# A change to a kernel

A Trainium2 kernel in raw Bass. Each change is traced through the code before it is run; then its result is given, and at the end why.

## The inputs

From the reference program:

~~~python
kernel_name = 'mk_decoder_preln_d1_seqx_r8_c6dde1'
~~~

The reference program's inputs, by name, type and shape:

~~~text
x: float32 [32, 64, 256]
ctx_1024: float32 [32, 64, 128]
fside_BxSx2_0: float32 [32, 64, 2]
L0_attn_Wq: float32 [256, 2048]
L0_attn_bq: float32 [2048]
L0_attn_Wk: float32 [256, 128]
L0_attn_bk: float32 [128]
L0_attn_Wv: float32 [256, 128]
L0_attn_bv: float32 [128]
L0_attn_Wo: float32 [2048, 256]
L0_attn_bo: float32 [256]
L0_xattn_Wq: float32 [256, 256]
L0_xattn_Wkv: float32 [128, 512]
L0_xattn_Wout: float32 [256, 256]
L0_xattn_bout: float32 [256]
L0_ffn_gate_w: float32 [16, 256]
L0_ffn_expert_up_w: float32 [16, 352, 256]
L0_ffn_expert_down_w: float32 [16, 256, 176]
L0_ffn_shared_up_w: float32 [704, 256]
L0_ffn_shared_down_w: float32 [256, 352]
~~~

## The kernel

This version passes the check below. Parts that the changes do not touch are left out, as marked.

~~~python
from contextlib import ExitStack
import concourse.bass as bass
from concourse import mybir
ALU = mybir.AluOpType
ACT = mybir.ActivationFunctionType
AX = mybir.AxisListType
F32 = mybir.dt.float32
BF16 = mybir.dt.bfloat16
I32 = mybir.dt.int32
U32 = mybir.dt.uint32
P = 128
D = 256
C2 = D // P
SEQ = 64
TOK = 2048
T = TOK // P
HEADS, HD = 32, 8
CTX = 128
E, TOPK, GROUPS, TOPG = 16, 4, 4, 2
INTER = 176
HALF_I = INTER // 2
SI = 352
SC = (SI + P - 1) // P
SIP = SC * P
REGION = TOK + P
ROW = D + 1 + E
PAD_TILE = E * REGION
# ... lines 28 to 34 stand in the diff
ASCALE = 1.0 / 128.0
TWO_PI_HI = 6.28125
TWO_PI_LO = 6.283185307179586 - 6.28125
ROUND = 1.5 * 2.0 ** 23
PI_IN = 3.1415925
AHEAD = 3
def decoder_kernel(nc, x, ctxT, pos, wk, wv, bk, bv, wo, bo, xwq, xwk, xwv, xwout, xbout, gate, upw, downw,
                   supw, sdownw, identity, identity_b, head_mask, inject_rows, before, rope_freq, region_base, iota_e,
                   token_ids, pad_rows, tile_ids, ones_f, ones_b, out):
    with ExitStack() as ctx:
        def sb(name, shape, dt=F32):
            return ctx.enter_context(nc.sbuf_tensor(name, shape, dt))
        def sem(name):
            return ctx.enter_context(nc.semaphore(name))
        routed = nc.dram_tensor("routed", [PAD_TILE + P, ROW], F32).ap()
        acc = [nc.dram_tensor(f"acc{k}", [ACC, D], F32).ap() for k in range(2)]
        scores = ctx.enter_context(nc.psum_tensor("scores", [P, 2048], F32))
        B4, B5, B6, B7 = (ctx.enter_context(nc.psum_tensor(f"bank{k}", [P, 512], F32)) for k in range(4, 8))
        SB = [scores[:, 512 * k:512 * k + 512] for k in range(4)]
        ident = sb("ident", [P, P])
# ... lines 55 to 60 left out
        freq = sb("freq", [P, 2])
# ... lines 62 to 65 left out
        pad = sb("pad", [P, ROW])
# ... lines 67 to 74 left out
        xwk_s = sb("xwk_s", [P, 2, D])
# ... lines 76 to 83 left out
        xres = sb("xres", [P, T, D])
        xn3T_all = sb("xn3T_all", [P, T, D])
        cosT = sb("cosT", [P, TOK])
        sinT = sb("sinT", [P, TOK])
        prob = sb("prob", [P, 2048])
        probT = sb("probT", [P, 16, P])
        ctxK = sb("ctxK", [P, P])
# ... lines 91 to 104 left out
        sum1 = sb("sum1", [P, 1])
# ... lines 106 to 167 left out
        tabT = sb("tabT", [1, 2, P], I32)
        kblk_flat = kblk[:].rearrange("p f b h k -> p (f b h k)")
        sg, saT = kblk_flat[:, 0:SIP], kblk_flat[:, SIP:2 * SIP]
        y = [cosT[:, D * k:D * k + D] for k in range(RING)]
        xg = [(sinT[:], probT[:].rearrange("p c q -> p (c q)"))[k % 2][:, ROW * (k // 2):ROW * (k // 2) + ROW] for k in range(RING)]
        xgT = xn1T
        sil = xn1[:, 0:INTER]
        act_ = xn2[:, 0:INTER]
        aT = xn2T[0:HALF_I, :].rearrange("p (c q) -> p c q", c=2)
        spare = {(eng.engine, k): eng.alloc_register(f"spare{k}") for eng in (nc.vector, nc.gpsimd, nc.tensor) for k in range(3)}
# ... lines 178 to 198 stand in the diff
            if isinstance(count, int):
                return count
            eng.reg_add(spare[eng.engine, k], count, 0)
            return spare[eng.engine, k]
        def past_wait(eng):
            eng.wait_ge(S["zero_set"], 5)
        def fin_part(k, q):
            place = ((cosT[:], sinT[:]), (prob[:], probT[:].rearrange("p c q -> p (c q)")))[k // 2][q]
            return place.rearrange("p (t d) -> p t d", d=D)[:, FT * (k % 2):FT * (k % 2) + FT, :]
        def first(t):
            return isinstance(t, int) and t == 0
        def drain(n, k):
            return isinstance(n, int) and n == T - 1 + k
        def more(n):
            return not isinstance(n, int) or n + 1 < T
        def loop1(eng, body):
            for n in range(AHEAD + 1):
                body(n, lambda k, n=n: k <= n)
            with eng.Fori(AHEAD + 1, T - 1) as n:
                body(n, lambda k: True)
            for n in range(T - 1, T + AHEAD):
                body(n, lambda k, n=n: n - k < T)
        posb = xn3T_all[:, 0:8, :].rearrange("p t d -> p (t d)")
        angle = xn3T_all[:, 8:16, :].rearrange("p t d -> p (t d)")
# ... lines 223 to 229 stand in the diff
            sp.dma_start(bk_s[:], bk.rearrange("(p a) -> p a", a=1)).then_inc(S["w1_in"], 16)
            sp.dma_start(bv_s[:], bv.rearrange("(p a) -> p a", a=1)).then_inc(S["w1_in"], 16)
            sp.dma_start(bo_s[:], bo.partition_broadcast(P)).then_inc(S["w1_in"], 16)
            sp.dma_start(hmask[:], head_mask).then_inc(S["w1_in"], 16)
            sp.dma_start(xwk_s[:], xwk.rearrange("v p n -> p v n")).then_inc(S["w1_in"], 16)
            sp.dma_start(prob[:].rearrange("p (h n) -> p h n", n=D),
                          wo.rearrange("(h d) n -> d h n", d=P)[:, 0:8, :]).then_inc(S["wo_in"], 16)
            sp.dma_start(probT[:].rearrange("p c q -> p (c q)").rearrange("p (h n) -> p h n", n=D),
                          wo.rearrange("(h d) n -> d h n", d=P)[:, 8:16, :]).then_inc(S["wo_in"], 16)
# ... lines 239 to 245 stand in the diff
            sp.dma_start(xwout_s[:], xwout.rearrange("(c p) n -> p c n", p=P)).then_inc(S["xw_in"], 16)
            sp.dma_start(gate_s[:], gate.rearrange("(c p) n -> p c n", p=P)).then_inc(S["xw_in"], 16)
            sp.dma_start(sup_s[:], supw).then_inc(S["sw_in"], 16)
            sp.dma_start(sdown_s[:], sdownw.rearrange("(c p) n -> p c n", p=P)).then_inc(S["sw_in"], 16)
            def step(n, live):
                if live(0):
                    if not first(n):
                        sp.wait_ge(S["kp_done"], n)
                    sp.dma_start(ctxK[:], ctxT[:, bass.ds(n * P, P)]).then_inc(S["ctxK_in"], 16)
                if live(1):
                    if not first(n - 1):
                        sp.wait_ge(S["v_done"], n - 1)
                    for hp in range(2):
                        sp.dma_start(ctxV[:, :, hp, :], ctxT[:, bass.ds((n - 1) * P, P)].rearrange("c (s k) -> c s k", s=2)) \
                            .then_inc(S["ctxV_in"], 16)
                if live(3):
                    d = n - 3
                    if first(d):
                        sp.wait_ge(S["zero_set"], 5)
                    for a in acc:
                        sp.dma_start(a[bass.ds(d * P, P), :], zeros[:]).then_inc(S["acc_zeroed"], 16)
                    sp.dma_start(up_s[:, bass.ds(d, 1), :, :].rearrange("p a c n -> p (a c n)"),
                                 upw[:, bass.ds(d, 1), :, :].rearrange("p a c n -> p (a c n)")).then_inc(S["rw_in"], 16)
                    sp.dma_start(down_s[:, bass.ds(d, 1), :, :].rearrange("p a c n -> p (a c n)"),
                                 downw[:, bass.ds(d, 1), :, :].rearrange("p a c n -> p (a c n)")).then_inc(S["rw_in"], 16)
# ... lines 271 to 298 stand in the diff
                             xres[:, FT * k:FT * (k + 1), :]).then_inc(S["out_done"], 16)
            sp.wait_ge(S["out_done"], 64)
        @block.gpsimd
        def _(pool):
            pool.memset(zeros[:], 0.0).then_inc(S["zero_set"], 1)
            pool.memset(p1[:], 0.0).then_inc(S["zero_set"], 1)
            pool.memset(mstack[:], 0.0).then_inc(S["zero_set"], 1)
            pool.memset(macc[:], 0.0).then_inc(S["zero_set"], 1)
            pool.memset(gmax[:], -1.0).then_inc(S["zero_set"], 1)
            pool.memset(vblk[:], 0.0).then_inc(S["vblk_set"], 1)
            pool.wait_ge(S["vblk_set"], 1)
            for hp in range(2):
                pool.memset(vblk[64 * hp:64 * hp + 64, :, :, hp, 8:9], 1.0).then_inc(S["vblk_set"], 1)
            pool.wait_ge(S["vblk_set"], 3)
            pool.wait_ge(S["wo_in"], 32)
            wob = prob[:]
            wob2 = probT[:].rearrange("p c q -> p (c q)")
            pool.tensor_tensor(wob, wob, wob2, op=ALU.add).then_inc(S["wosum_step"], 1)
            for k, w in enumerate((1024, 512)):
                pool.wait_ge(S["wosum_step"], k + 1)
# ... lines 319 to 325 stand in the diff
                    pool.wait_ge(S["x1_done"], t)
                pool.tensor_tensor(xbo[:], tile_of(xres, t), bo_s[:], op=ALU.add).then_inc(S["xbo_done"], 1)
            next_xbo(0)
            def step(n, live):
                a, b, c, d = n, n - 1, n - 2, n - 3
                if live(3):
                    pool.wait_ge(S["xn3T_ev"], d + 1)
                    pool.tensor_copy(tile_of(xn3T_all, d), xn3T[:]).then_inc(S["xn3T_kept"], 1)
                    held, away = hold(pool, d + 1), hold(pool, d * 16 * TOPK, 1)
                    past_wait(pool)
                    pool.wait_ge(S["xn3_done"], held)
                    if not first(d):
                        pool.wait_ge(S["scattered"], away)
                    pool.tensor_copy(xrow[:, 0:D], xn3[:]).then_inc(S["row_done"], 1)
                    pool.tensor_copy(xrow[:, D:D + 1].bitcast(I32), tokid[:, bass.ds(d, 1)]).then_inc(S["tok_done"], 1)
                if live(0):
                    pool.wait_ge(S["ks_done"], n + 1)
                    pool.tensor_tensor(kT[:], kr[:], ks[:], op=ALU.add).then_inc(S["kT_done"], 1)
                    pool.wait_ge(S["kT_done"], n + 1)
                    if not first(n):
                        pool.wait_ge(S["s_done"], 2 * n)
                    pool.tensor_tensor(kblk[:].rearrange("p f b h k -> p (f b) h k"),
                                       kT[:].rearrange("p f (b k) -> p (f b) k", k=SEQ)[:, :, None, :].to_broadcast([P, 4, 8, SEQ]),
                                       hmask[:, None, :, None].to_broadcast([P, 4, 8, SEQ]), op=ALU.mult).then_inc(S["kblk_done"], 1)
                if live(3):
                    held = hold(pool, d + 1)
                    past_wait(pool)
                    pool.wait_ge(S["row_done"], held)
                    pool.wait_ge(S["tok_done"], held)
                    pool.wait_ge(S["cw_done"], held)
                    pool.wait_ge(S["slots_done"], held)
                    for k in range(TOPK):
                        pool.indirect_dma_start(routed, bass.IndirectOffsetOnAxis(ap=sloti[:, k:k + 1], axis=0),
# ... lines 359 to 365 stand in the diff
                    if not first(b):
                        pool.wait_ge(S["x2_done"], b)
                    if first(b):
                        pool.wait_ge(S["xw_in"], 80)
                    pool.tensor_tensor(xbout1[:], tile_of(xres, b), xbout_s[:], op=ALU.add).then_inc(S["xbout_done"], 1)
            loop1(pool, step)
            pool.wait_ge(S["acc_zeroed"], 32 * (ACC // P))
            def add(t, k, seen):
                made = hold(pool, t + 1)
                before_it = None if seen is None else hold(pool, seen, 1)
                past_wait(pool)
                pool.wait_ge(S["y_done"], made)
                if before_it is not None:
                    pool.wait_ge(S[f"added{k % 2}"], before_it)
                pool.indirect_dma_start(acc[k % 2], bass.IndirectOffsetOnAxis(ap=xg[k][:, D:D + 1].bitcast(I32), axis=0),
# ... lines 381 to 389 stand in the diff
            act.dma_start(posb, pos).then_inc(S["pos_in"], 16)
            act.preload_act_table_set("natural_log_exp_and_others")
            def rsqrt(k, t):
                mv, lnv, rs, _, _ = ln[k]
                act.wait_ge(S[LN[k]["agg"]], t + 1)
                act.activation(lnv[:], mv[:, 1:2], ACT.Ln, bias=EPS).then_inc(S[LN[k]["lnv"]], 1)
                act.wait_ge(S[LN[k]["lnv"]], t + 1)
                act.activation(rs[:], lnv[:], ACT.Exp, scale=-0.5).then_inc(S[LN[k]["rs0"]], 1)
            def next_xn1T(t):
                act.wait_ge(S["xn1Tp_done"], t + 1)
                act.activation(xn1T[:], B4[:, 0:D], ACT.Copy).then_inc(S["xn1T_ev"], 1)
            def next_qkv(t):
                act.wait_ge(S["qkv1_done"], t + 1)
                act.activation(kT1[:], B4[:, 0:P], ACT.Identity, bias=bk_s[:]).then_inc(S["kT1_ev"], 1)
                act.activation(vT1[:], B4[:, P:2 * P], ACT.Identity, bias=bv_s[:]).then_inc(S["vT1_ev"], 1)
                act.activation(v1[:], B4[:, 2 * P:3 * P], ACT.Copy).then_inc(S["v1_ev"], 1)
            rsqrt(0, 0)
# ... lines 407 to 416 stand in the diff
                if h == 0 and not first(t):
                    act.wait_ge(S["tp_done"], 4 * t)
                act.activation(prob[:, 1024 * h:1024 * h + 1024], scores[:, 1024 * h:1024 * h + 1024],
                               ACT.Exp, scale=XSCALE).then_inc(S["prob_done"], 1)
            def quarter(t, q, bank):
                act.wait_ge(S["tp_done"], 4 * t + q + 1)
                act.activation(probT[:, 4 * q:4 * q + 4, :].rearrange("p c q -> p (c q)"), bank[:], ACT.Copy) \
                    .then_inc(S["tpA_ev"], 1)
            def shared_silu(t):
                act.wait_ge(S["supg_done"], t + 1)
                if not first(t):
                    act.wait_ge(S["saT_done"], t)
                act.activation(sg, SB[0][:, 0:SIP], ACT.Silu).then_inc(S["sg_done"], 1)
            def step(n, live):
                a, b, c, d = n, n - 1, n - 2, n - 3
                if live(2):
# ... lines 433 to 446 stand in the diff
                if more(n):
                    rsqrt(0, n + 1)
                if live(2):
                    quarter(c, 3, B7)
                if live(1):
                    act.wait_ge(S["xn2Tp_done"], b + 1)
                    act.activation(xn2T[:], B6[:, 0:D], ACT.Copy).then_inc(S["xn2T_ev"], 1)
                if live(0):
                    act.wait_ge(S["p1Tp_done"], a + 1)
                    act.activation(p1T[:], B5[:, 0:P], ACT.Copy).then_inc(S["p1T_ev"], 1)
                    act.wait_ge(S["oT1_done"], a + 1)
                    act.activation(oT1[:], B5[:, 0:P], ACT.Identity, bias=bv_s[:]).then_inc(S["oT1_ev"], 1)
# ... lines 459 to 461 left out
                if live(2):
                    act.wait_ge(S["o2Tp_done"], c + 1)
# ... lines 464 to 498 left out
            with act.Fori(FILL, T) as t:
                shared_silu(t)
            def transposed(k, n):
                act.wait_ge(S["xTp_done"], n)
                act.activation(xgT[:], B4[:, 0:D], ACT.Copy).then_inc(S["xgT_ev"], 1)
            def routed_tile(t, k, more):
                act.wait_ge(S["up_done"], t + 1)
                act.activation(sil, SB[0][:, 0:INTER], ACT.Silu).then_inc(S["sil_done"], 1)
                if more:
                    transposed(k, t + 2)
                act.wait_ge(S["aTp_done"], t + 1)
                act.activation(aT.rearrange("p c q -> p (c q)"), SB[2][0:HALF_I, 0:2 * P], ACT.Copy).then_inc(S["aT_ev"], 1)
# ... lines 511 to 521 stand in the diff
                held = hold(dve, t + 1)
                past_wait(dve)
                dve.wait_ge(S[LN[k]["bn"]], held)
                dve.bn_aggr(ln[k][0][:], st[:]).then_inc(S[LN[k]["agg"]], 1)
            def ln_stats(k, t):
                dve.bn_stats(st[:], tile_of(xres, t)).then_inc(S[LN[k]["bn"]], 1)
                ln_aggregate(k, t)
            def ln_step1(k, t):
                mv, _, rs, ntm, _ = ln[k]
                dve.wait_ge(S[LN[k]["rs0"]], t + 1)
                dve.tensor_scalar(ntm[:, 0:1], mv[:, 1:2], EPS, rs[:], ALU.add, ALU.mult).then_inc(S[LN[k]["nt"]], 1)
# ... lines 533 to 562 left out
            dve.tensor_scalar(angle, angle, PI_IN, -PI_IN, ALU.min, ALU.max).then_inc(S["angle_step"], 1)
            def quarter(t, q):
                dve.wait_ge(S["tp_done"], 4 * t + q + 1)
                dve.tensor_copy(probT[:, 4 * q:4 * q + 4, :].rearrange("p c q -> p (c q)"), B4[:]).then_inc(S["tpD_ev"], 1)
# ... lines 567 to 579 left out
                dve.tensor_scalar(prb[:], lex[:], lrs[:], None, ALU.mult).then_inc(S["r_step"], 1)
# ... lines 581 to 593 left out
                dve.tensor_copy(gidf[:], gidx[:, 0:TOPG]).then_inc(S["r_step"], 1)
# ... lines 595 to 598 left out
                dve.tensor_tensor(gm[:], ghot[:, 0, :], ghot[:, 1, :], op=ALU.add).then_inc(S["r_step"], 1)
# ... lines 600 to 604 left out
                dve.tensor_copy(eidf[:], eidx[:, 0:TOPK]).then_inc(S["eidf_done"], 1)
# ... lines 606 to 608 left out
                dve.tensor_scalar(wsum1[:], wsum[:], 1e-20, None, ALU.add).then_inc(S["r_step"], 1)
# ... lines 610 to 615 left out
                dve.tensor_reduce(self32[:], ehot[:].rearrange("p k e -> p e k"), AX.X, ALU.add).then_inc(S["r_step"], 1)
# ... lines 617 to 620 left out
                dve.tensor_copy(sel[:], self32[:]).then_inc(S["sel_done"], 1)
                dve.tensor_tensor(msel[:], msc[:], self32[:], op=ALU.mult).then_inc(S["msel_done"], 1)
# ... lines 623 to 630 left out
                dve.tensor_scalar(xrow[:, D + 1:ROW], msel[:], wrec[:], None, ALU.mult).then_inc(S["cw_done"], 1)
# ... lines 632 to 640 left out
                dve.tensor_copy(sloti[:], slotf[:]).then_inc(S["slots_done"], 1)
# ... lines 642 to 646 left out
                dve.tensor_tensor(saT, sg, SB[1][:, 0:SIP], op=ALU.mult).then_inc(S["saT_done"], 1)
            def shared_sum(t):
                dve.wait_ge(S["sdn_done"], t + 1)
                dve.tensor_tensor(tile_of(xres, t), SB[2][:, 0:D], tile_of(xres, t), op=ALU.add).then_inc(S["xs_done"], 1)
            def step(n, live):
# ... lines 652 to 654 left out
                if live(0):
                    dve.wait_ge(S["s1_done"], a + 1)
                    for h in range(2):
                        r = slice(SEQ * h, SEQ * h + SEQ)
                        dve.reduce_max(mx1[r, :], B5[r, r], AX.X).then_inc(S["mx1_done"], 1)
                if live(4):
                    slots_products(n - 4)
                if live(0):
                    dve.wait_ge(S["mx1_done"], 2 * a + 2)
                    dve.tensor_scalar(nmx1[:], mx1[:], -ASCALE, None, ALU.mult).then_inc(S["nmx1_done"], 1)
                if live(3):
                    dve.wait_ge(S["gate_done"], d + 1)
                    dve.reduce_max(lmx[:], B6[:, 0:E], AX.X).then_inc(S["lmx_done"], 1)
                if live(4):
                    slots_sums(n - 4)
                if live(3):
                    dve.wait_ge(S["lmx_done"], d + 1)
                    dve.tensor_scalar(lsh[:], B6[:, 0:E], lmx[:], None, ALU.subtract).then_inc(S["lsh_done"], 1)
                if live(4):
                    slots_whole(n - 4)
                if live(2):
# ... lines 676 to 689 stand in the diff
                if live(3):
                    best_groups(d, n + 1, more(n))
                elif more(n):
                    ln_step1(0, n + 1)
                    ln_step2(0, n + 1)
                    ln_step3(0, n + 1)
                    ln_step4(0, n + 1, xn1, "xn1_done")
                if live(1):
                    dve.wait_ge(S["q_done"], b + 1)
                    rope(B6, qr, qs, b, "qs_done")
                    dve.wait_ge(S["qs_done"], b + 1)
                    dve.tensor_tensor(qT[:], qr[:], qs[:], op=ALU.add).then_inc(S["qT_done"], 1)
                if live(2):
                    dve.wait_ge(S["av_done"], c + 1)
                    av = B4[:, 0:HEADS * 9].rearrange("p (h d) -> p h d", d=9)
                    dve.reciprocal(rden[:, :, None], av[:, :, 8:9]).then_inc(S["rden_done"], 1)
                    dve.wait_ge(S["rden_done"], c + 1)
# ... lines 707 to 713 left out
                    dve.tensor_tensor(tile_of(xres, a), B7[:, 0:D], xbo[:], op=ALU.add).then_inc(S["x1_done"], 1)
# ... lines 715 to 723 left out
                    dve.tensor_tensor(tile_of(xres, c), B6[:, 0:D], xbout1[:], op=ALU.add).then_inc(S["x2_done"], 1)
# ... lines 725 to 731 left out
                    dve.bn_stats(st[:], tile_of(xres, c)).then_inc(S["bn2"], 1)
# ... lines 733 to 741 left out
                    dve.tensor_scalar(mstack[:, :, 0:8], mS[:], -1.0, None, ALU.mult).then_inc(S["mhi_done"], 1)
                if live(0):
                    ln_step1(1, a)
                if live(1):
                    dve.wait_ge(S["mhi_done"], b + 1)
                    dve.scalar_tensor_tensor(mstack[:, :, 8:16], mS[:], -1.0, mstack[:, :, 0:8], ALU.mult, ALU.subtract) \
                        .then_inc(S["mlo_done"], 1)
# ... lines 749 to 755 left out
                elif live(2):
                    if not first(c):
                        dve.wait_ge(S["row_done"], c)
                    ln_step1(2, c)
                    ln_step2(2, c)
                    ln_step3(2, c)
                    ln_step4(2, c, xn3, "xn3_done")
# ... lines 763 to 770 stand in the diff
                    ln_step3(1, a)
                if live(2):
                    dve.wait_ge(S["xn3Tp_done"], c + 1)
                    if not first(c):
                        dve.wait_ge(S["xn3T_kept"], c)
                    dve.tensor_copy(xn3T[:], B6[:, 0:D]).then_inc(S["xn3T_ev"], 1)
                if live(3):
                    dve.wait_ge(S["pre_done"], d + 1)
                    dve.tensor_tensor(slotE[:], B5[:, 0:E], base_e[:], op=ALU.add).then_inc(S["slotE_done"], 1)
                    dve.tensor_tensor(macc[:], macc[:], sel[:], op=ALU.add).then_inc(S["macc_done"], 1)
                if live(0):
                    ln_step4(1, a, xn2, "xn2_done")
# ... lines 783 to 809 left out
            dve.tensor_copy(tail_i[:], tail_f[:]).then_inc(S["tab_done"], 1)
# ... lines 811 to 825 left out
            dve.tensor_copy(tabT[:].rearrange("a b t -> a (b t)"), B5[0:1, 0:2 * P]).then_inc(S["tab_done"], 1)
            shared_product(FILL - 1)
            shared_sum(FILL - 2)
            with dve.Fori(FILL, T) as t:
                shared_product(t)
                shared_sum(t - 1)
            shared_sum(T - 1)
            dve.wait_ge(S["tab_done"], 2)
            def gated(t):
                dve.wait_ge(S["sil_done"], t + 1)
                dve.tensor_tensor(act_, sil, SB[0][:, INTER:2 * INTER], op=ALU.mult).then_inc(S["a_done"], 1)
            def weighted(t, k):
                dve.wait_ge(S["dn_done"], t + 1)
                e = dve.value_load(tabT[0:1, 1, bass.ds(t, 1)], min_val=0, max_val=E - 1)
                dve.tensor_scalar(y[k], SB[1][:, 0:D], xg[k][:, bass.ds(e + (D + 1), 1)], None, ALU.mult).then_inc(S["y_done"], 1)
            for k in range(RING):
# ... lines 842 to 862 stand in the diff
                return last
            def quarter(bank, q):
                for j in range(4):
                    cc = 4 * q + j
                    last = pe.transpose(bank[:, j * P:j * P + P], prob[:, cc * P:cc * P + P], ident[:])
                return last
            def av(c0, c1):
                for cc in range(c0, c1):
                    for s_ in range(2):
                        r = slice(SEQ * s_, SEQ * s_ + SEQ)
                        last = pe.matmul(B4[r, 18 * cc:18 * cc + 18], probT[:, cc, r],
                                         vblk[:, s_, cc, :, :].rearrange("p h d -> p (h d)"), start=True, stop=True)
                return last
            def next_xn1T(t):
                pe.wait_ge(S["xn1_done"], t + 1)
                transpose2(B4, xn1).then_inc(S["xn1Tp_done"], 1)
            def scores_of(f, r_):
                g = slice(64 * r_, 64 * r_ + 64)
                for s_ in range(2):
                    q = slice(SEQ * s_, SEQ * s_ + SEQ)
                    last = pe.matmul(SB[2 * f + r_][q, :], qT[g, f, q], kblk[g, f, s_, :, :].rearrange("p h k -> p (h k)"),
                                     start=True, stop=False, skip_group_check=True)
                return last
            def next_qkv(t):
# ... lines 887 to 890 left out
                for h in range(C2):
                    last = pe.matmul(B4[:, 2 * P:3 * P], xn1T[:, h * P:h * P + P], wv_s[:, h, :], start=h == 0, stop=h == 1)
                last.then_inc(S["qkv1_done"], 1)
            def shared_up(t):
                for v, name in ((0, "supg_done"), (1, "supu_done")):
                    if not first(t):
                        pe.wait_ge(S[("sg_done", "saT_done")[v]], t)
                    for j in range(SC):
                        for h in range(C2):
                            last = pe.matmul(SB[v][:, j * P:j * P + P], sup_s[:, h, v, j * P:j * P + P],
# ... lines 901 to 903 left out
            def shared_down(t):
# ... lines 905 to 907 left out
                for j in range(SC):
                    last = pe.matmul(SB[2][:, 0:D], saT[:, j * P:j * P + P], sdown_s[:, j, :], start=j == 0, stop=j == SC - 1)
                last.then_inc(S["sdn_done"], 1)
            def step(n, live):
# ... lines 912 to 929 left out
                if live(2):
# ... lines 931 to 934 left out
                    quarter(B7, 1).then_inc(S["tp_done"], 1)
                if live(3):
                    pe.wait_ge(S["xn3T_ev"], d + 1)
                    for h in range(C2):
                        last = pe.matmul(B6[:, 0:E], xn3T[:, h * P:h * P + P], gate_s[:, h, :], start=h == 0, stop=h == 1)
                    last.then_inc(S["gate_done"], 1)
                if live(2):
                    pe.wait_ge(S["prob_done"], 2 * c + 2)
                    pe.wait_ge(S["tpD_ev"], 2 * c + 1)
                    quarter(B4, 2).then_inc(S["tp_done"], 1)
                    pe.wait_ge(S["tpA_ev"], 2 * c + 1)
                    quarter(B7, 3).then_inc(S["tp_done"], 1)
                if drain(n, 2):
                    pe.wait_ge(S["sw_in"], 32)
                    pe.wait_ge(S["xn3T_kept"], FILL)
                    shared_up(0)
# ... lines 951 to 957 stand in the diff
                    elif not first(b):
                        pe.wait_ge(S["mT_ev"], b)
                    transpose2(B6, xn2).then_inc(S["xn2Tp_done"], 1)
                if live(2):
                    pe.wait_ge(S["tpD_ev"], 2 * c + 2)
                    pe.wait_ge(S["vblk_ev"], 2 * c + 2)
                    av(0, 8)
                if live(1):
                    pe.wait_ge(S["xn2T_ev"], b + 1)
                    for f in range(2):
                        for v in range(2):
                            o = (2 * f + v) * P
                            for h in range(C2):
                                last = pe.matmul(B6[:, o:o + P], xwq_s[:, h, v, f * P:f * P + P], xn2T[:, h * P:h * P + P],
                                                 start=h == 0, stop=h == 1)
                    last.then_inc(S["q_done"], 1)
# ... lines 974 to 1013 left out
                if live(2):
# ... lines 1015 to 1019 left out
                    for h in range(C2):
                        last = pe.matmul(B6[:, 0:D], o2T[:, h * P:h * P + P], xwout_s[:, h, :], start=h == 0, stop=h == 1)
                    last.then_inc(S["wout_done"], 1)
                if live(1):
                    scores_of(1, 0)
                    scores_of(1, 1).then_inc(S["s_done"], 1)
                if more(n):
                    if live(2):
                        pe.wait_ge(S["o2_done"], c + 1)
                    else:
                        pe.wait_ge(S["v1_ev"], a + 1)
                    next_xn1T(a + 1)
                if live(1):
                    pe.wait_ge(S["ctxV_in"], 32 * (b + 1))
                    if live(2):
                        pe.wait_ge(S["o2T_ev"], c + 1)
                    for s_ in range(2):
# ... lines 1037 to 1042 stand in the diff
                        pe.wait_ge(S["x2_done"], c + 1)
                    pe.transpose(B6[:, 0:64].bitcast(BF16), mstack[:].rearrange("p r m -> p (r m)"), identb[:]) \
# ... lines 1045 to 1058 stand in the diff
                        g = slice(32 * r_, 32 * r_ + 32)
                        last = pe.matmul(SB[r_], mT[g, :], inj[g, :], start=False, stop=True, skip_group_check=True)
                        if r_ % 2:
                            last.then_inc(S["inj_done"], 1)
                if drain(n, 2):
                    shared_up(2)
                    shared_down(1)
# ... lines 1066 to 1068 left out
                if live(2):
                    pe.wait_ge(S["xn3_done"], c + 1)
                    if live(1):
                        pe.wait_ge(S["mT_ev"], b + 1)
                    transpose2(B6, xn3).then_inc(S["xn3Tp_done"], 1)
# ... lines 1074 to 1106 left out
            def up(t, e):
                pe.wait_ge(S["xgT_ev"], t + 1)
                for h in range(C2):
                    last = pe.matmul(SB[0][:, 0:2 * INTER], xgT[:, h * P:h * P + P],
                                     up_s[:, bass.ds(e, 1), h, :].rearrange("p a n -> p (a n)"), start=h == 0, stop=h == 1)
                last.then_inc(S["up_done"], 1)
            def down(t, e):
                pe.wait_ge(S["aT_ev"], t + 1)
                if not first(t):
                    pe.wait_ge(S["y_done"], t)
                for h in range(2):
                    last = pe.matmul(SB[1][:, 0:D], aT[:, h, :], down_s[:, bass.ds(e, 1), h, :].rearrange("p a n -> p (a n)"),
                                     start=h == 0, stop=h == 1)
                last.then_inc(S["dn_done"], 1)
            def gated_T(t):
                pe.wait_ge(S["a_done"], t + 1)
                for h in range(2):
                    last = pe.transpose(SB[2][0:HALF_I, h * P:h * P + P], act_[:, h * HALF_I:h * HALF_I + HALF_I], ident[:])
                last.then_inc(S["aTp_done"], 1)
# ... lines 1126 to 1134 stand in the diff
                    if not (is_first and k == 0):
                        down(t - 1, held_expert((k - 1) % 4))
                    gated_T(t)
# ... lines 1138 to 1151 stand in the diff
    import concourse.bacc as bacc
    from concourse import mybir as mb
    from concourse.bass_utils import run_bass_kernel_spmd
    f = np.float32
    a = {k: np.asarray(v) for k, v in inputs.items()}
    def swapped(w):
        return np.stack([w, w.reshape(w.shape[0], -1, 2)[:, :, ::-1].reshape(w.shape)])
    wkv = a["L0_xattn_Wkv"]
    sup = np.zeros((D, 2, SIP), f)
    sup[:, :, :SI] = a["L0_ffn_shared_up_w"].T.reshape(D, 2, SI)
    sdown = np.zeros((SIP, D), f)
    sdown[:SI] = a["L0_ffn_shared_down_w"].T
    part = np.arange(P)
# ... lines 1165 to 1205 left out
~~~

## The check

Each version is built for the chip and then run in the instruction-level simulator with its race detector on. The run must end, and the outputs must be finite and agree with the reference within bounds. A version can fail by a data race, a semaphore race, a deadlock, NaN or inf, wrong values, a read of memory that it has not written, or a refusal by the build. The simulator fills memory that was never written with NaN and refuses most reads of bytes that still belong to an earlier tile.

## Change 1, to the kernel above

~~~diff
--- before.py
+++ after.py
@@ -28,7 +28,9 @@
 FILL = 5
 FT = T // 4
 RING = 8
-RT = -(-((TOK * TOPK + E * (P - 1)) // P) // RING) * RING
+RT = (TOK * TOPK + E * (P - 1)) // P
+RINGS = -(-RT // RING)
+LAST = RT - (RINGS - 1) * RING
 ACC = TOK + P
 EPS = 1e-5
 XSCALE = float(HD) ** -0.5
@@ -178,21 +180,21 @@
         e_of = [nc.tensor.alloc_register(f"expert{k}") for k in range(4)]
         block = ctx.enter_context(nc.Block())
         S = {name: sem(name) for name in (
-            "aT_ev aTp_done a_done abs_done acc_zeroed agg0 agg1 agg2 angle_step av_done bn0 bn1 bn2 c1_in "
-            "cnt_done cos_done ctxK_in ctxV_in cw_done dn_done eidf_done eidx_done fin_add fin_in0 fin_in1 "
-            "fin_in2 fin_in3 fin_step gate_done ident_in inj_done kT1_ev kT_done kblk_done kp_done ks_done "
-            "lex_done lmx_done lnv0 lnv1 lnv2 lsh_done mT_ev mTp_done macc_done max_done mhi_done mlo_done "
-            "msel_done mx1_done nmx1_done nt0 nt1 nt2 o2T_ev o2Tp_done o2_done oT1_done oT1_ev out_done "
-            "p1T_ev p1Tp_done p1a p1b p1n_done pad_out pads_done pos_in pr1_done pre_done prob_done qT_done "
-            "q_done qkv1_done qs_done r_step rden_done row_done rs00 rs01 rs02 rstd0 rstd1 rstd2 rsum1_done "
-            "rw_in s1_done s_done saT_done scattered sdn_done sel_done sg_done sil_done sin_done slot4_done "
-            "slotE_done slotf_done slots_done supg_done supu_done sw_in t_step tabTp_done tab_done "
-            "tcols_done tok_done tpA_ev tpD_ev tp_done up_done v1_ev vT1_ev v_done vblk_ev vblk_set w1_in "
-            "wo_in wosum_done wosum_step wout_done wrec_done ws_step x0_in x1_done x2_done xTp_done x_in "
-            "xbo_done xbout_done xgT_ev xn1T_ev xn1Tp_done xn1_done xn2T_ev xn2Tp_done xn2_done xn3T_ev "
-            "xn3T_kept xn3Tp_done xn3_done xs_done xw_in y_done zero_set ").split()}
+            "aT_ev aTp_done a_done acc_zeroed agg0 agg1 agg2 angle_step av_done bn0 bn1 bn2 c1_in cnt_done "
+            "ctxK_in ctxV_in cw_done dn_done eidf_done eidx_done fin_add fin_step gate_done inj_done kT1_ev "
+            "kT_done kblk_done kp_done ks_done lex_done lmx_done lnv0 lnv1 lnv2 lsh_done mT_ev mTp_done "
+            "macc_done max_done mhi_done mlo_done msel_done mx1_done nmx1_done nt0 nt1 nt2 o2T_ev o2Tp_done "
+            "o2_done oT1_done oT1_ev out_done p1T_ev p1Tp_done p1_done p1n_done pads_done pos_in pr1_done "
+            "pre_done prob_done qT_done q_done qkv1_done qs_done r_step rden_done row_done rs00 rs01 rs02 "
+            "rstd0 rstd1 rstd2 rsum1_done rw_in s1_done s_done saT_done scattered sdn_done sel_done sg_done "
+            "sil_done slot4_done slotE_done slotf_done slots_done supg_done supu_done sw_in t_step "
+            "tabTp_done tab_done table_step tcols_done tok_done tpA_ev tpD_ev tp_done up_done v1_ev vT1_ev "
+            "v_done vblk_ev vblk_set w1_in wo_in wosum_done wosum_step wout_done wrec_done ws_step x0_in "
+            "x1_done x2_done xTp_done xbo_done xbout_done xgT_ev xn1T_ev xn1Tp_done xn1_done xn2T_ev "
+            "xn2Tp_done xn2_done xn3T_ev xn3T_kept xn3Tp_done xn3_done xs_done xw_in y_done zero_set ").split()}
         S.update({f"xg_in{k}": sem(f"xg_in{k}") for k in range(RING)})
         S.update({f"added{k}": sem(f"added{k}") for k in range(2)})
+        S.update({f"fin{q}_in{k}": sem(f"fin{q}_in{k}") for q in range(2) for k in range(4)})
         def tile_of(buf, t):
             return buf[:, bass.ds(t, 1), :].rearrange("p a d -> p (a d)")
         def hold(eng, count, k=0):
@@ -223,7 +225,7 @@
         LN = [{what: f"{what}{k}" for what in ("bn", "agg", "lnv", "rs0", "nt", "rstd")} for k in range(3)]
         @block.sync
         def _(sp):
-            sp.dma_start(ident[:], identity).then_inc(S["ident_in"], 16)
+            sp.dma_start(ident[:], identity).then_inc(S["w1_in"], 16)
             sp.dma_start(xres[:, 0:2, :], x[0:2 * P, :].rearrange("(t p) d -> p t d", p=P)).then_inc(S["x0_in"], 16)
             sp.dma_start(wk_s[:], wk.rearrange("(c p) n -> p c n", p=P)).then_inc(S["w1_in"], 16)
             sp.dma_start(wv_s[:], wv.rearrange("(c p) n -> p c n", p=P)).then_inc(S["w1_in"], 16)
@@ -239,7 +241,7 @@
             for dst, src in ((inj, inject_rows), (tri, before), (ones, ones_b), (identb, identity_b), (onesf, ones_f),
                              (base_e, region_base), (iota, iota_e), (tokid, token_ids), (tileid, tile_ids), (pad, pad_rows)):
                 sp.dma_start(dst[:], src).then_inc(S["c1_in"], 16)
-            sp.dma_start(xres[:, 2:T, :], x[2 * P:TOK, :].rearrange("(t p) d -> p t d", p=P)).then_inc(S["x_in"], 16)
+            sp.dma_start(xres[:, 2:T, :], x[2 * P:TOK, :].rearrange("(t p) d -> p t d", p=P)).then_inc(S["c1_in"], 16)
             sp.dma_start(xwv_s[:], xwv).then_inc(S["xw_in"], 16)
             sp.dma_start(xbout_s[:], xbout.partition_broadcast(P)).then_inc(S["xw_in"], 16)
             sp.dma_start(xwq_s[:], xwq).then_inc(S["xw_in"], 16)
@@ -271,28 +273,30 @@
             loop1(sp, step)
             for a in acc:
                 sp.dma_start(a[TOK:ACC, :], zeros[:]).then_inc(S["acc_zeroed"], 16)
-            sp.dma_start(routed[PAD_TILE:PAD_TILE + P, :], pad[:]).then_inc(S["pad_out"], 16)
+            sp.dma_start(routed[PAD_TILE:PAD_TILE + P, :], pad[:]).then_inc(S["pads_done"], 16)
             sp.wait_ge(S["tab_done"], 2)
             sp.wait_ge(S["scattered"], 16 * TOPK * T)
             for e in range(E):
                 end = sp.value_load(tail_i[0:1, e:e + 1], min_val=e * REGION, max_val=e * REGION + TOK)
                 sp.dma_start(routed[bass.ds(end, P), :], pad[:]).then_inc(S["pads_done"], 16)
-            sp.wait_ge(S["pads_done"], 16 * E)
-            sp.wait_ge(S["pad_out"], 16)
+            sp.wait_ge(S["pads_done"], 16 * (E + 1))
             for k in range(RING):
                 row = sp.value_load(tabT[0:1, 0, k:k + 1], min_val=0, max_val=PAD_TILE)
                 sp.dma_start(xg[k], routed[bass.ds(row, P), :]).then_inc(S[f"xg_in{k}"], 16)
-            with sp.Fori(1, RT // RING) as g:
+            def next_rows(g, k):
+                sp.wait_ge(S[f"added{k % 2}"], g * 16 * (RING // 2) - 16 * (RING // 2 - 1 - k // 2))
+                row = sp.value_load(tabT[0:1, 0, bass.ds(g * RING + k, 1)], min_val=0, max_val=PAD_TILE)
+                sp.dma_start(xg[k], routed[bass.ds(row, P), :]).then_inc(S[f"xg_in{k}"], 16)
+            with sp.Fori(1, RINGS - 1) as g:
                 for k in range(RING):
-                    sp.wait_ge(S[f"added{k % 2}"], g * 16 * (RING // 2) - 16 * (RING // 2 - 1 - k // 2))
-                    row = sp.value_load(tabT[0:1, 0, bass.ds(g * RING + k, 1)], min_val=0, max_val=PAD_TILE)
-                    sp.dma_start(xg[k], routed[bass.ds(row, P), :]).then_inc(S[f"xg_in{k}"], 16)
-            sp.wait_ge(S["added0"], 16 * (RT // 2))
-            sp.wait_ge(S["added1"], 16 * (RT // 2))
-            for k in range(4):
-                for q in range(2):
+                    next_rows(g, k)
+            for k in range(LAST):
+                next_rows(RINGS - 1, k)
+            for q in ((RT - 2) % 2, (RT - 1) % 2):
+                sp.wait_ge(S[f"added{q}"], 16 * ((RT + 1 - q) // 2))
+                for k in range(4):
                     sp.dma_start(fin_part(k, q), acc[q][FT * P * k:FT * P * (k + 1), :].rearrange("(t p) d -> p t d", p=P)) \
-                        .then_inc(S[f"fin_in{k}"], 16)
+                        .then_inc(S[f"fin{q}_in{k}"], 16)
             for k in range(4):
                 sp.wait_ge(S["fin_add"], k + 1)
                 sp.dma_start(out[FT * P * k:FT * P * (k + 1), :].rearrange("(t p) d -> p t d", p=P),
@@ -319,7 +323,7 @@
                 pool.tensor_tensor(wob[:, 0:w], wob[:, 0:w], wob[:, w:2 * w], op=ALU.add).then_inc(S["wosum_step"], 1)
             pool.wait_ge(S["wosum_step"], 3)
             pool.tensor_tensor(wosum[:], wob[:, 0:D], wob[:, D:2 * D], op=ALU.add).then_inc(S["wosum_done"], 1)
-            pool.wait_ge(S["w1_in"], 112)
+            pool.wait_ge(S["w1_in"], 128)
             pool.wait_ge(S["x0_in"], 16)
             def next_xbo(t):
                 if not first(t):
@@ -359,7 +363,7 @@
                                                 xrow[:], None).then_inc(S["scattered"], 16)
                 if more(n):
                     if first(n - 1):
-                        pool.wait_ge(S["x_in"], 16)
+                        pool.wait_ge(S["c1_in"], 176)
                     next_xbo(n + 1)
                 if live(1):
                     pool.wait_ge(S["x1_done"], b + 1)
@@ -381,9 +385,12 @@
                                         y[k], None, compute_op=ALU.add).then_inc(S[f"added{k % 2}"], 16)
             for k in range(RING):
                 add(k, k, None if k < 2 else 16 * (k // 2))
-            with pool.Fori(1, RT // RING) as g:
+            with pool.Fori(1, RINGS - 1) as g:
                 for k in range(RING):
                     add(g * RING + k, k, g * 16 * (RING // 2) + 16 * (k // 2))
+            for k in range(LAST):
+                g = RINGS - 1
+                add(g * RING + k, k, g * 16 * (RING // 2) + 16 * (k // 2))
         @block.scalar
         def _(act):
             act.dma_start(freq[:], rope_freq).then_inc(S["pos_in"], 16)
@@ -407,10 +414,10 @@
             next_xn1T(0)
             next_qkv(0)
             act.wait_ge(S["angle_step"], 6)
-            act.activation(sinT[:], angle, ACT.Sin, scale=freq[:, 1:2]).then_inc(S["sin_done"], 1)
-            act.activation(posb, angle, ACT.Abs).then_inc(S["abs_done"], 1)
-            act.wait_ge(S["abs_done"], 1)
-            act.activation(cosT[:], posb, ACT.Sin, scale=-1.0, bias=1.5707963267948966).then_inc(S["cos_done"], 1)
+            act.activation(sinT[:], angle, ACT.Sin, scale=freq[:, 1:2]).then_inc(S["table_step"], 1)
+            act.activation(posb, angle, ACT.Abs).then_inc(S["table_step"], 1)
+            act.wait_ge(S["table_step"], 2)
+            act.activation(cosT[:], posb, ACT.Sin, scale=-1.0, bias=1.5707963267948966).then_inc(S["table_step"], 1)
             act.preload_act_table_set("natural_log_exp_and_others")
             def probabilities(t, h):
                 act.wait_ge(S["inj_done"], 2 * t + 1 + h)
@@ -433,14 +440,14 @@
                     probabilities(c, 1)
                     quarter(c, 1, B7)
                 if live(0):
-                    for h, name in ((0, "p1a"), (1, "p1b")):
+                    for h in range(2):
                         r = slice(SEQ * h, SEQ * h + SEQ)
                         if h == 0:
                             act.wait_ge(S["nmx1_done"], a + 1)
                             if not first(a):
                                 act.wait_ge(S["p1n_done"], a)
                         act.activation(p1[r, r], B5[r, r], ACT.Exp, bias=nmx1[r, :], scale=ASCALE,
-                                       accum_out=sum1[r, :]).then_inc(S[name], 1)
+                                       accum_out=sum1[r, :]).then_inc(S["p1_done"], 1)
                 if live(3):
                     act.wait_ge(S["lsh_done"], d + 1)
                     act.activation(lex[:], lsh[:], ACT.Exp, accum_out=lsum[:]).then_inc(S["lex_done"], 1)
@@ -511,11 +518,11 @@
             transposed(0, 1)
             for k in range(RING):
                 routed_tile(k, k, True)
-            with act.Fori(1, RT // RING - 1) as g:
+            with act.Fori(1, RINGS - 1) as g:
                 for k in range(RING):
                     routed_tile(g * RING + k, k, True)
-            for k in range(RING):
-                routed_tile(RT - RING + k, k, k < RING - 1)
+            for k in range(LAST):
+                routed_tile(RT - LAST + k, k, k < LAST - 1)
         @block.vector
         def _(dve):
             def ln_aggregate(k, t):
@@ -676,14 +683,12 @@
                     quarter(c, 2)
                 if more(n):
                     if first(n - 1):
-                        dve.wait_ge(S["x_in"], 16)
-                        dve.wait_ge(S["c1_in"], 160)
+                        dve.wait_ge(S["c1_in"], 176)
                     dve.bn_stats(st[:], tile_of(xres, n + 1)).then_inc(S["bn0"], 1)
                 if more(n):
                     ln_aggregate(0, n + 1)
                 if live(0):
-                    dve.wait_ge(S["p1a"], a + 1)
-                    dve.wait_ge(S["p1b"], a + 1)
+                    dve.wait_ge(S["p1_done"], 2 * a + 2)
                     dve.reciprocal(rsum1[:], sum1[:]).then_inc(S["rsum1_done"], 1)
                     dve.wait_ge(S["rsum1_done"], a + 1)
                     dve.tensor_scalar(p1n[:], p1[:], rsum1[:], None, ALU.mult).then_inc(S["p1n_done"], 1)
@@ -763,8 +768,7 @@
                 if live(0):
                     dve.wait_ge(S["kp_done"], a + 1)
                     if first(a):
-                        dve.wait_ge(S["cos_done"], 1)
-                        dve.wait_ge(S["sin_done"], 1)
+                        dve.wait_ge(S["table_step"], 3)
                     else:
                         dve.wait_ge(S["kT_done"], a)
                     rope(B7, kr, ks, a, "ks_done")
@@ -842,21 +846,24 @@
                 gated(k)
                 if k:
                     weighted(k - 1, k - 1)
-            with dve.Fori(1, RT // RING) as g:
+            with dve.Fori(1, RINGS - 1) as g:
                 for k in range(RING):
                     gated(g * RING + k)
                     weighted(g * RING + k - 1, (k - 1) % RING)
-            weighted(RT - 1, RING - 1)
-            for k in range(4):
-                dve.wait_ge(S[f"fin_in{k}"], 32)
-                part = xres[:, FT * k:FT * (k + 1), :]
-                dve.tensor_tensor(part, part, fin_part(k, 0), op=ALU.add).then_inc(S["fin_step"], 1)
-                dve.wait_ge(S["fin_step"], k + 1)
-                dve.tensor_tensor(part, part, fin_part(k, 1), op=ALU.add).then_inc(S["fin_add"], 1)
+            for k in range(LAST):
+                gated(RT - LAST + k)
+                weighted(RT - LAST + k - 1, (k - 1) % RING)
+            weighted(RT - 1, LAST - 1)
+            for q, name in (((RT - 2) % 2, "fin_step"), ((RT - 1) % 2, "fin_add")):
+                for k in range(4):
+                    dve.wait_ge(S[f"fin{q}_in{k}"], 16)
+                    if name == "fin_add":
+                        dve.wait_ge(S["fin_step"], k + 1)
+                    part = xres[:, FT * k:FT * (k + 1), :]
+                    dve.tensor_tensor(part, part, fin_part(k, q), op=ALU.add).then_inc(S[name], 1)
         @block.tensor
         def _(pe):
-            pe.wait_ge(S["ident_in"], 16)
-            pe.wait_ge(S["w1_in"], 112)
+            pe.wait_ge(S["w1_in"], 128)
             def transpose2(bank, src):
                 for h in range(2):
                     last = pe.transpose(bank[:, h * P:h * P + P], src[:, h * P:h * P + P], ident[:])
@@ -951,7 +958,7 @@
                 if live(1):
                     if first(b):
                         pe.wait_ge(S["xw_in"], 80)
-                        pe.wait_ge(S["c1_in"], 160)
+                        pe.wait_ge(S["c1_in"], 176)
                     pe.wait_ge(S["xn2_done"], b + 1)
                     if live(3):
                         pe.wait_ge(S["lsh_done"], d + 1)
@@ -1037,6 +1044,14 @@
                         last = pe.matmul(B5[:, D * s_:D * s_ + D], ctxV[:, s_, :, :].rearrange("c h k -> c (h k)"),
                                          xwv_s[:], start=True, stop=True)
                     last.then_inc(S["v_done"], 1)
+                if live(0):
+                    pe.wait_ge(S["ctxK_in"], 16 * (a + 1))
+                    pe.wait_ge(S["x1_done"], a + 1)
+                    for f in range(2):
+                        for v in range(2):
+                            o = (2 * f + v) * P
+                            last = pe.matmul(B7[:, o:o + P], xwk_s[:, v, f * P:f * P + P], ctxK[:], start=True, stop=True)
+                    last.then_inc(S["kp_done"], 1)
                 if live(1):
                     pe.wait_ge(S["mlo_done"], b + 1)
                     if live(2):
@@ -1045,14 +1060,6 @@
                         .then_inc(S["mTp_done"], 1)
                 if more(n):
                     next_qkv(a + 1)
-                if live(0):
-                    pe.wait_ge(S["ctxK_in"], 16 * (a + 1))
-                    pe.wait_ge(S["x1_done"], a + 1)
-                    for f in range(2):
-                        for v in range(2):
-                            o = (2 * f + v) * P
-                            last = pe.matmul(B7[:, o:o + P], xwk_s[:, v, f * P:f * P + P], ctxK[:], start=True, stop=True)
-                    last.then_inc(S["kp_done"], 1)
                 if live(1):
                     pe.wait_ge(S["mT_ev"], b + 1)
                     for r_ in range(4):
@@ -1126,9 +1133,9 @@
             def held_expert(k):
                 return pe.snap(e_of[k], min_val=0, max_val=E - 1)
             def ring(g, is_first, is_last):
-                for k in range(RING):
+                for k in range(LAST if is_last else RING):
                     t = g * RING + k
-                    more_tiles = not (is_last and k == RING - 1)
+                    more_tiles = not (is_last and k == LAST - 1)
                     if more_tiles:
                         pe.reg_add(e_of[(k + 1) % 4], expert(t + 1), 0)
                         rows_in(t + 1, (k + 1) % RING, g + (1 if k == RING - 1 else 0))
@@ -1138,14 +1145,14 @@
                     if more_tiles:
                         up(t + 1, held_expert((k + 1) % 4))
                 if is_last:
-                    down(RT - 1, held_expert((RING - 1) % 4))
+                    down(RT - 1, held_expert((LAST - 1) % 4))
             rows_in(0, 0, 0)
             pe.reg_add(e_of[0], expert(0), 0)
             up(0, held_expert(0))
             ring(0, True, False)
-            with pe.Fori(1, RT // RING - 1) as g:
+            with pe.Fori(1, RINGS - 1) as g:
                 ring(g, False, False)
-            ring(RT // RING - 1, False, True)
+            ring(RINGS - 1, False, True)
 def kernel(**inputs):
     import numpy as np
     import ml_dtypes
~~~

### Trace

1. Hunks in the diff's order.
- Constants: RT, RINGS, LAST.
- Semaphore list: `ident_in`, `x_in`, `pad_out`, `abs_done`, `sin_done`, `cos_done`, `p1a`, `p1b` and `fin_in{k}` go; `p1_done`, `table_step` and eight `fin{q}_in{k}` come.
- SP: `ident` counts on `w1_in`, the large `xres` load on `c1_in`.
- SP tail: pad on `pads_done`; ring loop split with a short last ring; final loads go q by q into `fin_part` (cosT, sinT, prob, probT).
- Pool: waits `w1_in` 128 and `c1_in` 176; short last ring of `add`.
- Act: `table_step`, `p1_done`, short last ring.
- DVE: `c1_in` 176, `p1_done`, `table_step` 3, short last ring, two-pass final sum.
- PE: `w1_in` 128, `c1_in` 176, the `kp_done` block (B7) moved ahead of the mstack transpose and `next_qkv`, short last ring.

2. Constants. TOK * TOPK = 8192, E * (P - 1) = 2032, sum 10224; 10224 // 128 = 79. Formerly this was rounded up to 80. Now RT = 79, RINGS = 10, LAST = 79 - 72 = 7. The sum of ceil(n_e / 128) with total 8192 is at most 79, so no real tile is dropped.

3. `w1_in`: ident, wk, wv, bk, bv, bo, hmask, xwk are 8 DMAs, or 128. Both printed waits take the full total, so no partial count is used. `c1_in`: ten tables and the `xres` load, 11 * 16 = 176, and the three printed waits ask for 176. Pool and DVE wait at n = 1, before tile 2 is touched. The loads depend on nothing, so the longer wait closes no cycle.

4. `pads_done`: one pad tile plus E tails is 17 * 16, and the wait is `16 * (E + 1)`. No smaller wait on it is printed. The pad tile lies at PAD_TILE, past every tail region. This closes.

5. `table_step`: Sin makes 1, Abs 2; `act.wait_ge(S["table_step"], 2)` needs both, and the third increment comes only from the Sin behind that wait. DVE waits for 3. `p1_done`: two activations per tile, and `2 * a + 2` needs both; the next tile's pair stands behind `p1n_done`. Both close.

6. The moved `kp_done` block. Does it overwrite B7 before a reader is done? It keeps `ctxK_in` and `x1_done` a + 1; the latter is the DVE add that reads `B7[:, 0:D]`. The blocks it jumps write B6 (`mstack` transpose) and B4 (`next_qkv`), not B7. Could it deadlock? DVE makes `x1_done` ahead of the `mstack` arithmetic that makes `mlo_done`, and in the printed part nothing between x1 and there waits on the blocks jumped. It closes on the printed lines.

7. Ring counts. Act: 8 tiles, then g = 1..8, giving 8..71, then 72..78 with `transposed` stopped at k = 6. DVE: `gated(72..78)`, `weighted(71..77)`, then `weighted(78, 6)`. PE: `ring(9, False, True)` runs k = 0..6 and ends with `down(78, held_expert(2))`; 78 % 4 = 2. SP: `next_rows(9, 0)` waits `added0` for 576 - 48 = 528 = 33 even tiles, 0..64, and tile 64 was the previous user of slot 0. Pool: `add(78, 6, 624)` waits `added0` for 39 even tiles, 0..76. All agree.

8. Final loads, counts. `for q in ((RT - 2) % 2, (RT - 1) % 2)` gives q = 1 then q = 0. For q = 1 the wait is 16 * (79 // 2) = 624, the 39 odd tiles 1..77. For q = 0 it is 16 * 40 = 640, the even tiles 0..78. Each acc is complete before it is read. DRAM is therefore ordered.

9. Final loads, destinations. Formerly both `added0` and `added1` totals were awaited before any load, so every ring buffer was dead. Now the q = 1 loads start when tile 77 has been added, with tile 78 possibly still live. Do they land on tile 78's buffers? `fin_part(k, 1)` is sinT for k = 0, 1 and probT for k = 2, 3. With D = 256, FT = 4, the parts are columns 0..1023 and 1024..2047. Tile 78 uses slot 6: `xg[6]` is `(sinT, probT)[0]`, columns 273 * 3 = 819 to 1091 of sinT. Its index column is 819 + 256 = 1075 and its weight columns are 1076..1091. So `fin_part(1, 1)`, sinT columns 1024..2047, covers the index and weight columns of tile 78.

10. Who reads these late? `weighted(78, 6)` on DVE reads `xg[k][:, bass.ds(e + (D + 1), 1)]`, and the pool's `add(78, ...)` reads `xg[k][:, D:D + 1].bitcast(I32)` as offsets for its indirect DMA.

11. Is there a chain from them to SP's load? SP waits only `added1` >= 624. That follows the completion of the DMA of `add(77)`, which was issued after `y_done` >= 78, that is after `weighted(77)`. `weighted(78)` stands after `weighted(77)` on DVE, behind `dn_done` 79, and PE's `down(78)` itself waits `y_done` 78. `add(78)` stands after `add(77)` on pool, behind `y_done` 79 and `added0` 624. None of these is an ancestor of `added1` = 624. Even its own increment goes to `added0`, which SP awaits only in the next q pass.

12. Does queue order help? `add(77)`'s completion says nothing about a later pool instruction's offset reads. Nor does SP share a queue with DVE. The Trainium skill's DMA page names the completion semaphore as the ordering that a kernel author has; here the awaited one belongs to tile 77. In ordinary timing the `weighted(78)` read probably comes early, since a DMA costs about 2 µs, so values might even come out right. That is timing, not an order.

13. Remaining places. probT holds odd slots only, whose last tile is 77, already added, so `fin_part(2, 1)` and `fin_part(3, 1)` do not meet tile 78. The q = 0 loads write cosT, where `y[6]` is columns 1536..1791, but they wait `added0` 640, after the DMA that reads it. The DVE two-pass sum waits `fin{q}_in{k}` for 16, one DMA each, and `fin_step` k + 1 orders the in-place second add. These close.

14. Weighing. Counts, ring bounds, merged semaphores and the moved matmuls hold on the printed lines. One fault remains: the SP write of sinT columns 1024..2047 is unordered with the DVE weight read and the pool offset read of tile 78 in columns 1075..1091. Nothing deadlocks before it. The forecast is a data race on sinT at the early q = 1 final load.

Verdict before the run: it fails with a data race (chance of passing: 7 in 100).

### Result

The version failed with a data race.

~~~text
RaceCondition: Single-core race (core 0)
WRITE(sinT) without proper synchronization with prior op READ(sinT) that updates added0 to 640, but this WRITE only waited on added0 >= 624. The current op is SDMA packets on HWDGE queue of SP (qSPDynamicHW) engines 0,1,2,3,4,5,6,7,8,9,10,11,12,13,14,15 (#240 on engine 0).
Prior Instruction I-1279 :  PL DMACopy out=[dt.float32@acc0_set:[[256, 2176], [1, 256]]] in=[dt.float32@cosT_set+1536:[[2048, 128], [1, 256]], dt.int32@sinT_set+1075:[[2048, 128], [1, 1]], R[Pool_last_index_1277]] queue=qPoolDynamic mode=Copy oob_is_err=True cce_op=AluOpType.add single_packet=False ant_dge_precooked=False  update:S[added0]+=16
Current Instruction I-805 :  SP DMACopy out=[dt.float32@sinT_set+1024:[[2048, 128], [256, 4], [1, 256]]] in=[dt.float32@acc1_set+131072:[[256, 128], [32768, 4], [1, 256]]] queue=qSPDynamicHW mode=Copy oob_is_err=True cce_op=AluOpType.bypass single_packet=False ant_dge_precooked=True  update:S[fin1_in1]+=16
~~~

## Trying a fix

Steps 9 to 11 found it. Current is `fin1_in1`, writing sinT from 1024 after `added0`'s partner total only; prior is `add(78)`, reading offsets at 1075 and raising `added0` to 640. The early q = 1 loads need dead buffers: `prob` and `probT` are, so sinT should serve q = 0.

~~~diff
--- before.py
+++ after.py
@@ -206,5 +206,5 @@
             eng.wait_ge(S["zero_set"], 5)
         def fin_part(k, q):
-            place = ((cosT[:], sinT[:]), (prob[:], probT[:].rearrange("p c q -> p (c q)")))[k // 2][q]
+            place = ((cosT[:], sinT[:]), (prob[:], probT[:].rearrange("p c q -> p (c q)")))[1 - (RT - 1 - q) % 2][k // 2]
             return place.rearrange("p (t d) -> p t d", d=D)[:, FT * (k % 2):FT * (k % 2) + FT, :]
         def first(t):
~~~

With RT = 79, q = 1 now fills `prob` and `probT`, and q = 0 fills cosT and sinT after `added0` reaches 640, behind tile 78's offset and weight reads. The printed routed phase uses no `prob`, and probT's last tile is 77, covered by 624. Each load keeps its own 1024 columns, and loader and adder share `fin_part`. The remaining risk is a late use of `prob` in a left-out line, or another fault hidden by this one. Chance of passing: 77 in 100.

The patched version failed with a data race.

~~~text
RaceCondition: Single-core race (core 0)
WRITE(cosT) without proper synchronization with prior op READ(cosT) that updates added0 to 640, but this WRITE only waited on added0 >= 624. Both are SDMA packets (numbered per (queue, engine) ring, over the whole run, in the order their producers registered them): prior is packets on SWDGE queue 0 (qPoolDynamic) engines 0,1,2,3,4,5,6,7,8,9,10,11,12,13,14,15 (#142 on engine 0); current is packets on HWDGE queue of SP (qSPDynamicHW) engines 0,1,2,3,4,5,6,7,8,9,10,11,12,13,14,15 (#240 on engine 0): different DMA queues, and nothing but a waited semaphore orders packets across queues. Remedy: wai [cut]
[cut]
~~~

### A second try, on top of the first

The cause named first stands; its patch chose the wrong pair. In `[1 - (RT - 1 - q) % 2]`, q = 1 gives 77 % 2 = 1 and so index 0, the pair cosT and sinT, when the early loads were meant for index 1. The SP write at packet #240, which waited only on `added0` >= 624, therefore meets cosT. `add(78)`, whose completion makes 640, reads `y[6]` there, columns 1536 to 1791, inside the part of k = 1, columns 1024 to 2047. The two are on different DMA queues; the rest of the message is cut. Index q itself gives what is needed: q = 1 takes `prob` and `probT`, while q = 0 takes cosT and sinT and has waited for `added0` 640. The early pass is kept, and no wait changes.

~~~diff
--- before.py
+++ after.py
@@ -206,5 +206,5 @@
             eng.wait_ge(S["zero_set"], 5)
         def fin_part(k, q):
-            place = ((cosT[:], sinT[:]), (prob[:], probT[:].rearrange("p c q -> p (c q)")))[1 - (RT - 1 - q) % 2][k // 2]
+            place = ((cosT[:], sinT[:]), (prob[:], probT[:].rearrange("p c q -> p (c q)")))[q][k // 2]
             return place.rearrange("p (t d) -> p t d", d=D)[:, FT * (k % 2):FT * (k % 2) + FT, :]
         def first(t):
~~~

For q = 1 the index is now 1, so the loads behind `added1` 624 touch only `prob`, idle in the printed routed phase, and `probT`, whose last tile 77 is added by then. For q = 0 it is 0, and `added0` 640 follows tile 78's reads of `y[6]` and `xg[6]`. All eight parts stay distinct. A left-out use of `prob` or a further hidden race remains possible, but both look unlikely. Chance of passing: 88 in 100.

The patched version passed the check.

The passing run confirms that the pair `prob` and `probT` is free for the early q = 1 loads; the patched version was not run on a chip. The patch cures the fault: both reads of tile 78 now precede every write to sinT and cosT by a final load. No wait is added and no part of the change is given up. The first try's forecast, "q = 1 now fills `prob` and `probT`", was false of its own patch, which gave cosT and sinT. That `prob` is idle partly rests on left-out lines.

## Why change 1 failed

A wait on a completion semaphore orders the increments that its count covers and what is itself ordered before them; here that leaves out the reads of tile 78. The Trainium skill's DMA page makes it the ordering that a kernel author has, and, as the first try's message puts it, nothing but a waited semaphore orders packets across queues; here no such wait covered tile 78. Before the change, the full totals of both `added0` and `added1` were awaited before any final load, which protected these buffers.

A chip would be exposed as well: a late offset or weight read would take accumulator data. How often that happens is not run.

The trace in hindsight. Step 9 decided it, and steps 10 and 11 supplied the readers and the missing order; the result confirms the Pool offset read. Both counts in the first message are of `added0`: 640 is step 8's total with tile 78, and 624 is step 7's count through tile 76. The DVE weight read in columns 1076 to 1091 is not named by the message; by the code it is equally unordered. The patched version closes both, since its early loads touch neither sinT nor cosT.

Step 13 looked at `y[6]` in cosT and found it safe because the q = 0 loads wait for 640. The first try's run showed the other side of that: cosT filled by the early pass is a race too.

Step 13's finding that the probT loads do not meet tile 78 holds, and the patched version still relies on it. Step 6 rested partly on left-out lines. The patched version keeps the merged semaphores, the moved `kp_done` block and the short last ring.

To carry over. When a joint wait on two counters is split so that one half's loads start early, list what the other half's unfinished work may still read or write, index and scale columns included. Either keep the early destinations off those bytes, or make each overlapping load wait for that work.
